# A change to a kernel

A Trainium2 kernel in raw Bass. Each change is traced through the code before it is run; then its result is given, and at the end why.

## The inputs

From the reference program:

~~~python
kernel_name = 'mk_lm_tower_d1_tok_ids1024_r4_ae53a8'
~~~

The reference program's inputs, by name, type and shape:

~~~text
x: int32 [16, 128]
mask_BS_i1_0: int32 [16, 128]
L0_tok_emb: float32 [28, 256]
L0_tok_pca_lookup: float32 [28, 20]
L0_tok_proj_w: float32 [20, 256]
L0_tok_proj_b: float32 [256]
L0_tok_fus_w: float32 [512, 256]
L0_tok_fus_b: float32 [256]
L0_tok_ln_g: float32 [256]
L0_tok_ln_b: float32 [256]
L0_attn_Wq: float32 [256, 256]
L0_attn_Wv: float32 [256, 256]
L0_attn_q_norm_w: float32 [16, 16]
L0_attn_v_norm_w: float32 [16, 16]
L0_ffn_w1: float32 [1024, 256]
L0_ffn_conv_w: float32 [1024, 1, 3]
L0_ffn_conv_b: float32 [1024]
L0_ffn_w2: float32 [256, 1024]
~~~

## The kernel

This version passes the check below. Parts that the changes do not touch are left out, as marked.

~~~python
import concourse.bass as bass
from concourse import mybir
from contextlib import ExitStack
F32 = mybir.dt.float32
F16 = mybir.dt.float16
I32 = mybir.dt.int32
I8 = mybir.dt.int8
ALU = mybir.AluOpType
ACT = mybir.ActivationFunctionType
AX = mybir.AxisListType
B, T, D = 16, 128, 256
V, PCA = 28, 20
NH, DH = 16, 16
HID = 1024
U = 2
NP = B // U
KC = D // 128
NJ = HID // 128
C = T // 2
NG = 4
EPS = 1e-5
RMS_EPS = 1e-8
XS = 256.0
QMAX = 127.0
ROUND = 1.5 * 2.0 ** 23
def lm_tower_kernel(nc, ids, mask, embT, pcaT, projwT, projb, fusw, fusb, ln_g, ln_b,
                    wqT, wvT, qw, vw, w1T, convw, convb, w2T, out):
    ctx = ExitStack()
    with ctx:
        def sb(name, shape, dt=F32):
            return ctx.enter_context(nc.sbuf_tensor(name, shape, dt))
        def pb(name):
            return ctx.enter_context(nc.psum_tensor(name, [128, 512], F32))
        def sem(name):
            return ctx.enter_context(nc.semaphore(name))
# ... lines 36 to 68 left out
        cw_x = sb("cw_x", [128, NJ, 3])
        cb_s = sb("cb_s", [128, NJ])
# ... lines 71 to 76 left out
        parity = sb("parity", [128, 2])
# ... lines 78 to 83 left out
        sq_junk = sb("sq_junk", [128, D])
        ssf = sb("ssf", [128, U])
# ... lines 86 to 88 left out
        mv1 = sb("mv1", [128, U, 2])
        var1 = sb("var1", [128, U])
        rstd1 = sb("rstd1", [128, U])
        X = sb("X", [128, U, D])
        XT = sb("XT", [128, KC, U, T])
        KM = sb("KM", [128, KC * U * 2, 2, C])
        QT = sb("QT", [128, KC, U, T])
        QP = sb("QP", [128, KC * U, NG, T])
        Qsq = sb("Qsq", [128, KC, U, T])
        Vsq = sb("Vsq", [128, U * D])
        ss = sb("ss", [128, 64])
        ssv = sb("ssv", [128, 64])
        sneg = sb("sneg", [128, 64])
        rsq = sb("rsq", [128, 64])
        rr = sb("rr", [128, 64])
        Vn = sb("Vn", [128, U, D])
        VD = sb("VD", [128, U, 2, D])
        BD = sb("BD", [128, U * KC, 128])
        ST = [sb(f"ST{k}", [128, 512]) for k in range(KC)]
# ... lines 108 to 119 left out
        adeq = sb("adeq", [128, U])
        xq8 = sb("xq8", [128, U, D], I8)
        xs = sb("xs", [128, 2, U, D], F16)
        xsT = sb("xsT", [128, 2 * U * KC * 128], F16)
        xsT_v = xsT[:, :].rearrange("p (h u k t) -> p h u k t", h=2, u=U, k=KC)
        hid = sb("hid", [128, NJ, U, T])
        mx = sb("mx", [128, 2, U * T])
        mx1 = sb("mx1", [128, U * T])
        hmax = sb("hmax", [128, U])
        hmc = sb("hmc", [128, U])
# ... lines 130 to 132 left out
        rb = sb("rb", [128, U * T])
        hq = sb("hq", [128, NJ, U, T], F16)
        y = sb("y", [128, U, D])
        PA = [pb("PA0"), pb("PA1")]
        PS = [pb("PS0"), pb("PS1")]
        PO = pb("PO")
        HB = [pb("PH0"), pb("PH1")]
        PY = pb("PY")
        def hidps(j):
            return HB[j % 2][:, 0:U * T]
        def stream(g, u):
            return h[:, bass.ds(g * (U * D) + u * D, D)]
        hid_f = hid[:, :, :, :].rearrange("p j u t -> p (j u t)")
        hq_f = hq[:, :, :, :].rearrange("p j u t -> p (j u t)")
        ld_ids, ld_tab, ld_tab2, ld_att, ld_w1, ld_w2, ld_small = (sem(n) for n in (
            "ld_ids", "ld_tab", "ld_tab2", "ld_att", "ld_w1", "ld_w2", "ld_small"))
        pool_c = sem("pool_c")
# ... lines 150 to 157 left out
        fused_ps, ssf_ok, rstd0_v, rstd0_ok = sem("fused_ps"), sem("ssf_ok"), sem("rstd0_v"), sem("rstd0_ok")
        h1_ok, bn1_ok, mv1_ok, rstd1_v, rstd1_ok = (sem(n) for n in (
            "h1_ok", "bn1_ok", "mv1_ok", "rstd1_v", "rstd1_ok"))
        bn1_seen, bn2_seen, sp_seen = sem("bn1_seen"), sem("bn2_seen"), sem("sp_seen")
        x_ok, xt_ps, xt_ok, km_ok = sem("x_ok"), sem("xt_ps"), sem("xt_ok"), sem("km_ok")
        qt_ps, v_ps, qt_ok, qsq_ok, vsq_ok = sem("qt_ps"), sem("v_ps"), sem("qt_ok"), sem("qsq_ok"), sem("vsq_ok")
        ssq_ps, ss_ok = sem("ssq_ps"), sem("ss_ok")
        rr_c = sem("rr_c")
        qp_ok, vn_ok, vd_ok = sem("qp_ok"), sem("vn_ok"), sem("vd_ok")
        state_ps, bd_ok, s_ps, st_ok, av_ps = sem("state_ps"), sem("bd_ok"), sem("s_ps"), sem("st_ok"), sem("av_ps")
        o1_ok, o2_ok, h2_ok = sem("o1_ok"), sem("o2_ok"), sem("h2_ok")
# ... lines 169 to 171 left out
        xq_ok, xs_hi, xs_ok, xst_ps, xst_ok = (sem(n) for n in ("xq_ok", "xs_hi", "xs_ok", "xst_ps", "xst_ok"))
        h_ps, tap1_ok, tap0_ok, conv_ok, silu_ok = (sem(n) for n in (
            "h_ps", "tap1_ok", "tap0_ok", "conv_ok", "silu_ok"))
        mx_c, mx_ok, mt_ps = sem("mx_c"), sem("mx_ok"), sem("mt_ps")
        b_c = sem("b_c")
        rb_ps, rb_ok, hs_ok, hq_ok, y_ps, y_ok, out_done = (sem(n) for n in (
            "rb_ps", "rb_ok", "hs_ok", "hq_ok", "y_ps", "y_ok", "out_done"))
        def wait(eng, s, value):
            if not (isinstance(value, int) and value <= 0):
                eng.wait_ge(s, value)
        def pipeline(eng, step):
            def pair(n):
                return n if 0 <= n < NP else None
            for n in range(3):
                step(pair(n), pair(n - 1), pair(n - 2), pair(n - 3))
            with eng.Fori(3, NP) as n:
                step(n, n - 1, n - 2, n - 3)
            for n in range(NP, NP + 3):
                step(pair(n), pair(n - 1), pair(n - 2), pair(n - 3))
        def on(stage, g, *part):
            if g is not None:
                stage(g, *part)
        block = ctx.enter_context(nc.Block())
# ... lines 195 to 217 left out
            def features(g):
                wait(sp, fused_ps, 2 * g)
                sp.sem_inc(sp_seen, 1)
                if isinstance(g, int) and g == 0:
                    wait(sp, feat_ok, 128)
                sp.dma_start(feat_p[:, :], feat[:, bass.ds(g * (U * T), U * T)]).then_inc(featp_ok, 16)
# ... lines 224 to 243 left out
            def store(g):
                wait(sp, y_ok, g + 1)
                sp.dma_start(out[bass.ds(g * U, U), :, :].rearrange("b t d -> t b d"),
                             y[:, :, :]).then_inc(out_done, 16)
            def step(a, b, c, d):
                on(features, a)
                on(spread_q, a)
                on(store, d)
                on(spread_v, a)
# ... lines 253 to 255 left out
        def _(pool):
# ... lines 257 to 275 left out
            def inv_root0(g):
                wait(pool, ssf_ok, 2 * g + 2)
                wait(pool, h1_ok, 2 * g)
                nc.gpsimd.tensor_tensor(var0[:, :], ssf[:, :], epsf[:, :], ALU.add).then_inc(rstd0_v, 1)
                wait(pool, rstd0_v, g + 1)
                nc.gpsimd.tensor_tensor(rstd0[:, :], var0[:, :], neghalf[:, 0:U], ALU.pow).then_inc(rstd0_ok, 1)
            def inv_root1(g):
                wait(pool, mv1_ok, 2 * g + 2)
                wait(pool, x_ok, g)
                nc.gpsimd.tensor_tensor(var1[:, :], mv1[:, :, 1], epsf[:, :], ALU.add).then_inc(rstd1_v, 1)
                wait(pool, rstd1_v, g + 1)
                nc.gpsimd.tensor_tensor(rstd1[:, :], var1[:, :], neghalf[:, 0:U], ALU.pow).then_inc(rstd1_ok, 1)
# ... lines 288 to 297 left out
            def inv_root2(g):
# ... lines 299 to 301 left out
                wait(pool, rstd2_v, g + 1)
                nc.gpsimd.tensor_tensor(rstd2[:, :], var2[:, :], neghalf[:, 0:U], ALU.pow).then_inc(rstd2_ok, 1)
            def quantise(g, c):
                if c == 0:
                    wait(pool, rb_ok, g + 1)
                part = hid[:, 2 * c:2 * c + 2, :, :].rearrange("p j u t -> p j (u t)")
                nc.gpsimd.tensor_tensor(part, part, rb[:, None, :].to_broadcast([128, 2, U * T]), ALU.mult
                                        ).then_inc(hs_ok, 1)
            def step(a, b, c, d):
                on(quantise, d, 0)
                on(quantise, d, 1)
                on(inv_root0, a)
                on(quantise, d, 2)
                on(inv_root1, a)
                on(quantise, d, 3)
                on(residual, b)
                on(inv_root2, b)
            pipeline(pool, step)
        @block.scalar
        def _(act):
            for dst, src in ((embT_s[:, :, :], embT.rearrange("(k p) v -> p k v", p=128)),
# ... lines 323 to 330 left out
            act.wait_ge(pf_ps, 1)
            nc.scalar.activation(pf_s[:, :], PA[0][0:PCA, 0:D], ACT.Copy).then_inc(pf_ok, 1)
            act.wait_ge(pool_c, 8)
            nc.scalar.activation(ident16[:, :], ident[:, :], ACT.Copy).then_inc(pf_ok, 1)
            def squares0(g):
                for u in range(U):
                    wait(act, fused_ps, 2 * g + u + 1)
                    wait(act, rstd0_v, g)
                    wait(act, ssf_ok, 2 * g + u)
                    nc.scalar.activation(sq_junk[:, :], PA[u][:, 0:D], ACT.Square, scale=D ** -0.5,
                                         accum_out=ssf[:, u:u + 1]).then_inc(ssf_ok, 1)
            def take_xt(g):
                wait(act, xt_ps, g + 1)
                wait(act, v_ps, g)
                wait(act, km_ok, g)
                nc.scalar.activation(XT[:, :, :, :].rearrange("p k u t -> p (k u t)"), PA[0][:, :],
                                     ACT.Copy).then_inc(xt_ok, 1)
            def take_q(g):
                if isinstance(g, int) and g == 0:
                    wait(act, ld_att, 64)
                wait(act, qt_ps, g + 1)
                wait(act, qp_ok, 64 * g)
                wait(act, av_ps, 4 * g)
                for k in range(KC):
                    ins = nc.scalar.activation(QT[:, k, :, :].rearrange("p u t -> p (u t)"),
                                               PA[1][:, k * U * T:(k + 1) * U * T], ACT.Copy,
                                               scale=qw_s[:, k:k + 1])
                ins.then_inc(qt_ok, 1)
                wait(act, ssq_ps, g)
                nc.scalar.activation(Qsq[:, :, :, :].rearrange("p k u t -> p (k u t)"), PA[1][:, :],
                                     ACT.Square, scale=DH ** -0.5).then_inc(qsq_ok, 1)
            def square_v(g):
                wait(act, v_ps, g + 1)
                wait(act, ss_ok, 2 * g)
                nc.scalar.activation(Vsq[:, :], PA[0][:, :], ACT.Square, scale=DH ** -0.5).then_inc(vsq_ok, 1)
            def take_xs(g):
                wait(act, xst_ps, g + 1)
                wait(act, h_ps, 8 * g)
                nc.scalar.activation(xsT[:, :], PS[0][:, :].bitcast(F16), ACT.Copy).then_inc(xst_ok, 1)
            def tap1(g, j):
                if isinstance(g, int) and g == 0 and j == 0:
                    wait(act, w_ok, 3)
                wait(act, hq_ok, 4 * g + j // 2 - 3)
                wait(act, h_ps, 8 * g + j + 1)
                nc.scalar.activation(hid[:, j, :, :].rearrange("p u t -> p (u t)"), hidps(j), ACT.Identity,
                                     bias=cb_s[:, j:j + 1], scale=cw_x[:, j, 1:2]).then_inc(tap1_ok, 1)
            def silu(g, c):
                wait(act, conv_ok, 8 * g + 2 * c + 2)
                part = hid_f[:, c * 512:(c + 1) * 512]
                nc.scalar.activation(part, part, ACT.Silu).then_inc(silu_ok, 1)
            def take_rb(g):
                wait(act, rb_ps, g + 1)
                nc.scalar.activation(rb[:, :], PY[:, 256:512], ACT.Copy).then_inc(rb_ok, 1)
            w_junk = hid_f[:, :]
            def weight_sums():
                act.wait_ge(ld_w1, 16)
                nc.scalar.activation(w_junk, w1_s[:, :], ACT.Abs, accum_out=wabs[:, 0:1]).then_inc(wabs_ok, 1)
                act.wait_ge(ld_w2, 16)
                act.wait_ge(wabs_ok, 1)
                nc.scalar.activation(w_junk, w2_s[:, :], ACT.Abs, accum_out=wabs[:, 1:2]).then_inc(wabs_ok, 1)
            def step(a, b, c, d):
                on(take_rb, d)
                on(tap1, c, 0)
                on(squares0, a)
                on(tap1, c, 1)
                on(tap1, c, 2)
                on(tap1, c, 3)
                on(silu, c, 0)
                on(take_xt, a)
                on(tap1, c, 4)
                on(tap1, c, 5)
                on(silu, c, 1)
                on(take_q, a)
                on(square_v, a)
                if isinstance(a, int) and a == 0:
                    weight_sums()
                on(tap1, c, 6)
                on(tap1, c, 7)
                on(silu, c, 2)
                on(silu, c, 3)
                on(take_xs, b)
            pipeline(act, step)
        @block.tensor
        def _(pe):
# ... lines 415 to 437 left out
            def transpose_x(g):
                wait(pe, x_ok, g + 1)
                for k in range(KC):
                    for u in range(U):
                        at = (k * U + u) * T
                        ins = nc.tensor.transpose(PA[0][:, at:at + T], X[:, u, k * 128:(k + 1) * 128], ident[:, :])
                ins.then_inc(xt_ps, 1)
            def project(g):
                if isinstance(g, int) and g == 0:
                    wait(pe, ld_att, 64)
                wait(pe, xt_ok, g + 1)
                wait(pe, h1_ok, 2 * g + 2)
                for m in range(KC):
                    for k in range(KC):
                        ins = nc.tensor.matmul(PA[1][:, m * U * T:(m + 1) * U * T],
                                               wq_s[:, k, m * 128:(m + 1) * 128],
                                               XT[:, k, :, :].rearrange("p u t -> p (u t)"),
                                               start=(k == 0), stop=(k == KC - 1))
                ins.then_inc(qt_ps, 1)
                for u in range(U):
                    for k in range(KC):
                        ins = nc.tensor.matmul(PA[0][:, u * D:(u + 1) * D], XT[:, k, u, :], wv_s[:, k, :],
                                               start=(k == 0), stop=(k == KC - 1))
                ins.then_inc(v_ps, 1)
# ... lines 462 to 546 left out
            def down(g):
                if isinstance(g, int) and g == 0:
                    wait(pe, w_ok, 2)
                wait(pe, hq_ok, 4 * g + 4)
                for u in range(U):
                    for j in range(NJ):
                        ins = nc.tensor.matmul(PY[:, u * D:(u + 1) * D], hq[:, j, u, :], w2q[:, j, :],
                                               start=(j == 0), stop=(j == NJ - 1))
                ins.then_inc(y_ps, 1)
            def weight_sums():
                pe.wait_ge(wabs_ok, 2)
                nc.tensor.matmul(PY[:, 0:2], ones[:, :], wabs[:, :], start=True, stop=True).then_inc(wsum_ps, 1)
            def step(a, b, c, d):
                on(scores, b, 0, 0)
                on(scores, b, 0, 1)
                on(state, b)
                on(spread_scale, d)
                on(fuse, a)
                on(attend, b, 0, 0)
                on(scores, b, 1, 0)
                on(hidden, c, 0)
                on(hidden, c, 1)
                on(attend, b, 0, 1)
                on(scores, b, 1, 1)
                on(hidden, c, 2)
                on(attend, b, 1, 0)
                on(attend, b, 1, 1)
                on(hidden, c, 3)
                on(transpose_x, a)
                on(hidden, c, 4)
                on(down, d)
                on(project, a)
                on(hidden, c, 5)
                on(hidden, c, 6)
                on(sum_q, a)
                on(hidden, c, 7)
                if isinstance(a, int) and a == 0:
                    weight_sums()
                on(turn_max, c)
                on(transpose_xs, b)
            pipeline(pe, step)
        @block.vector
        def _(dve):
# ... lines 590 to 600 left out
            def seqs(t):
                return t[:, :].rearrange("p (b t) -> p b t", b=4)
# ... lines 603 to 638 left out
            dve.wait_ge(dve_c, 18)
            dve.wait_ge(ld_tab2, 32)
            nc.vector.tensor_tensor(table[:, D:2 * D], table[:, 0:D], lng_b[:, :], ALU.mult).then_inc(tab_ok, 1)
            def ternary_weights():
                dve.wait_ge(wsum_ps, 1)
                nc.vector.tensor_scalar(wmean[:, :], PY[:, 0:2], 1.0 / (D * HID), 1e-5, ALU.mult, ALU.max
                                        ).then_inc(dve_c, 1)
                dve.wait_ge(dve_c, 19)
                nc.vector.reciprocal(winv[:, :], wmean[:, :]).then_inc(dve_c, 1)
                dve.wait_ge(dve_c, 20)
                dve.wait_ge(ld_small, 32)
                w1q_f = w1q[:, :, :].rearrange("p k n -> p (k n)")
                w2q_f = w2q[:, :, :].rearrange("p j n -> p (j n)")
                nc.vector.tensor_scalar(w8[:, :], w1_s[:, :], winv[:, 0:1], None, ALU.mult).then_inc(dve_c, 1)
                dve.wait_ge(dve_c, 21)
                nc.vector.tensor_scalar(w1q_f, w8[:, :], 1.0, -1.0, ALU.min, ALU.max).then_inc(w_ok, 1)
                dve.wait_ge(w_ok, 1)
                nc.vector.tensor_scalar(w8[:, :], w2_s[:, :], winv[:, 1:2], None, ALU.mult).then_inc(dve_c, 1)
                dve.wait_ge(dve_c, 22)
                nc.vector.tensor_scalar(w2q_f, w8[:, :], 1.0, -1.0, ALU.min, ALU.max).then_inc(w_ok, 1)
                nc.vector.tensor_scalar(cw_x[:, :, :].rearrange("p j n -> p (j n)"),
                                        cw_s[:, :, :].rearrange("p j n -> p (j n)"),
                                        wmean[:, 0:1], 1.0 / XS, ALU.mult, ALU.mult).then_inc(w_ok, 1)
            def embed(g):
                wait(dve, rstd0_ok, g + 1)
                for u in range(U):
                    nc.vector.scalar_tensor_tensor(out=stream(g, u), in0=PA[u][:, D:2 * D], scalar=rstd0[:, u:u + 1],
                                                   in1=lnb_b[:, :], op0=ALU.mult, op1=ALU.add).then_inc(h1_ok, 1)
                wait(dve, h1_ok, 2 * g + 2)
                dve.sem_inc(bn1_seen, 1)
                for u in range(U):
                    nc.vector.bn_stats(bst[:, u, :], stream(g, u)).then_inc(bn1_ok, 1)
                wait(dve, rstd1_v, g)
                for u in range(U):
                    wait(dve, bn1_ok, 2 * g + u + 1)
                    dve.sem_inc(bn1_seen, 1)
                    nc.vector.bn_aggr(mv1[:, u, :], bst[:, u, :]).then_inc(mv1_ok, 1)
            def normalise(g):
                wait(dve, rstd1_ok, g + 1)
                wait(dve, state_ps, g)
                for u in range(U):
                    ins = nc.vector.tensor_scalar(X[:, u, :], stream(g, u), mv1[:, u, 0:1], rstd1[:, u:u + 1],
                                                  ALU.subtract, ALU.mult)
                ins.then_inc(x_ok, 1)
            def split_parity(g):
                wait(dve, xt_ok, g + 1)
                wait(dve, s_ps, 4 * g)
                for r in range(2):
                    ins = nc.vector.tensor_scalar(KM[:, :, r, :],
                                                  XT[:, :, :, :].rearrange("p k u (b m) -> p (k u b) m", b=2),
                                                  parity[:, r:r + 1], None, ALU.mult)
                ins.then_inc(km_ok, 1)
            def sums(g):
                wait(dve, vsq_ok, g + 1)
                nc.vector.tensor_reduce(ss[:, 32:64], Vsq[:, :].rearrange("p (n e) -> p n e", e=DH),
                                        AX.X, ALU.add).then_inc(ss_ok, 1)
                wait(dve, ssq_ps, g + 1)
                nc.vector.tensor_copy(ss[:, 0:32], PA[1][:, 0:32]).then_inc(ss_ok, 1)
            def inv_roots_qv(g):
                wait(dve, ss_ok, 2 * g + 2)
                wait(dve, o1_ok, g)
                nc.vector.tensor_scalar(ssv[:, :], ss[:, :], RMS_EPS, None, ALU.add).then_inc(rr_c, 1)
                wait(dve, rr_c, 12 * g + 1)
                nc.vector.tensor_scalar(sneg[:, :], ssv[:, :], -0.5, None, ALU.mult).then_inc(rr_c, 1)
                nc.vector.tensor_scalar(rr[:, :].bitcast(I32), ssv[:, :].bitcast(I32), -0.5, float(0x5F3759DF),
                                        ALU.mult, ALU.add).then_inc(rr_c, 1)
                for n in range(3):
                    wait(dve, rr_c, 12 * g + 3 + 3 * n)
                    nc.vector.tensor_tensor(rsq[:, :], rr[:, :], rr[:, :], ALU.mult).then_inc(rr_c, 1)
                    wait(dve, rr_c, 12 * g + 4 + 3 * n)
                    nc.vector.tensor_tensor(rsq[:, :], rsq[:, :], sneg[:, :], ALU.mult).then_inc(rr_c, 1)
                    wait(dve, rr_c, 12 * g + 5 + 3 * n)
                    nc.vector.scalar_tensor_tensor(out=rr[:, :], in0=rsq[:, :], scalar=1.5, in1=rr[:, :],
                                                   op0=ALU.add, op1=ALU.mult).then_inc(rr_c, 1)
            def scale_v(g):
                wait(dve, rr_c, 12 * g + 12)
                wait(dve, vd_ok, 64 * g)
                nc.vector.tensor_tensor(Vn[:, :, :].rearrange("p u (n e) -> p (u n) e", e=DH),
                                        PA[0][:, :].rearrange("p (n e) -> p n e", e=DH),
                                        rr[:, 32:64, None].to_broadcast([128, 32, DH]), ALU.mult).then_inc(vn_ok, 1)
# ... lines 719 to 742 left out
                    wait(dve, bn2_ok, 2 * g + u + 1)
                    dve.sem_inc(bn2_seen, 1)
                    nc.vector.bn_aggr(mv2[:, u, :], bst2[:, u, :]).then_inc(mv2_ok, 1)
            def quantise_x(g):
                wait(dve, rstd2_ok, g + 1)
                for u in range(U):
                    nc.vector.tensor_scalar(xn[:, u, :], stream(g, u), mv2[:, u, 0:1],
                                            rstd2[:, u:u + 1], ALU.subtract, ALU.mult).then_inc(xn_ok, 1)
                wait(dve, xn_ok, 2 * g + 2)
                nc.vector.tensor_reduce(amax[:, :], xn[:, :, :], AX.X, ALU.max, apply_absolute_value=True
                                        ).then_inc(a_c, 1)
                wait(dve, a_c, 5 * g + 1)
                nc.vector.tensor_scalar(amc[:, :], amax[:, :], 1e-5, None, ALU.max).then_inc(a_c, 1)
                wait(dve, a_c, 5 * g + 2)
                nc.vector.reciprocal(ainv[:, :], amc[:, :]).then_inc(a_c, 1)
                nc.vector.tensor_scalar(adeq[:, :], amc[:, :], 1.0 / QMAX, XS, ALU.mult, ALU.mult).then_inc(a_c, 1)
                wait(dve, a_c, 5 * g + 4)
                nc.vector.tensor_scalar(ascale[:, :], ainv[:, :], QMAX, None, ALU.mult).then_inc(a_c, 1)
                wait(dve, a_c, 5 * g + 5)
                for u in range(U):
                    nc.vector.tensor_scalar(xq8[:, u, :], xn[:, u, :], ascale[:, u:u + 1], None, ALU.mult
                                            ).then_inc(xq_ok, 1)
                wait(dve, xst_ps, g)
                for u in range(U):
                    wait(dve, xq_ok, 2 * g + u + 1)
                    nc.vector.tensor_scalar(xs[:, 0, u, :], xq8[:, u, :], adeq[:, u:u + 1], None, ALU.mult
                                            ).then_inc(xs_hi, 1)
                for u in range(U):
                    wait(dve, xs_hi, 2 * g + u + 1)
                    nc.vector.scalar_tensor_tensor(out=xs[:, 1, u, :], in0=xq8[:, u, :], scalar=adeq[:, u:u + 1],
                                                   in1=xs[:, 0, u, :], op0=ALU.mult, op1=ALU.subtract
                                                   ).then_inc(xs_ok, 1)
            def conv(g, j):
                wait(dve, tap1_ok, 8 * g + j + 1)
                ps = hidps(j).rearrange("p (u t) -> p u t", u=U)
                nc.vector.scalar_tensor_tensor(out=hid[:, j, :, 1:T], in0=ps[:, :, 0:T - 1], scalar=cw_x[:, j, 0:1],
                                               in1=hid[:, j, :, 1:T], op0=ALU.mult, op1=ALU.add).then_inc(tap0_ok, 1)
                wait(dve, tap0_ok, 8 * g + j + 1)
                nc.vector.scalar_tensor_tensor(out=hid[:, j, :, 0:T - 1], in0=ps[:, :, 1:T], scalar=cw_x[:, j, 2:3],
                                               in1=hid[:, j, :, 0:T - 1], op0=ALU.mult, op1=ALU.add
                                               ).then_inc(conv_ok, 1)
            def hid_max(g, c):
                wait(dve, silu_ok, 4 * g + 2 * c + 2)
                if c == 0:
                    wait(dve, mx_ok, g)
                nc.vector.tensor_reduce(mx[:, c, :],
                                        hid[:, 4 * c:4 * c + 4, :, :].rearrange("p j u t -> p (u t) j"),
                                        AX.X, ALU.max, apply_absolute_value=True).then_inc(mx_c, 1)
                if c == 1:
                    wait(dve, mx_c, 2 * g + 2)
                    wait(dve, mt_ps, g)
                    nc.vector.tensor_tensor(mx1[:, :], mx[:, 0, :], mx[:, 1, :], ALU.max).then_inc(mx_ok, 1)
            def hid_scales(g):
# ... lines 796 to 802 left out
                wait(dve, b_c, 5 * g + 3)
                nc.vector.tensor_scalar(hscale[:, :], hinv[:, :], QMAX, None, ALU.mult).then_inc(b_c, 1)
                nc.vector.tensor_scalar(hdeq[:, :], hmc[:, :], wmean[:, 1:2], 1.0 / QMAX, ALU.mult, ALU.mult
                                        ).then_inc(b_c, 1)
            def round_hid(g, c):
                wait(dve, hs_ok, 4 * g + c + 1)
                if c == 0:
                    wait(dve, y_ps, g)
                nc.vector.tensor_scalar(hq_f[:, c * 512:(c + 1) * 512], hid_f[:, c * 512:(c + 1) * 512],
                                        ROUND, ROUND, ALU.add, ALU.subtract).then_inc(hq_ok, 1)
            def finish(g):
                wait(dve, y_ps, g + 1)
                wait(dve, b_c, 5 * g + 5)
                wait(dve, out_done, 16 * g)
                for u in range(U):
                    ins = nc.vector.scalar_tensor_tensor(
                        out=y[:, u, :], in0=PY[:, u * D:(u + 1) * D], scalar=hdeq[:, u:u + 1],
                        in1=stream(g, u), op0=ALU.mult, op1=ALU.add)
                ins.then_inc(y_ok, 1)
            def step(a, b, c, d):
                on(mask_scores, b, 0, 0)
                on(mask_scores, b, 0, 1)
                on(mask_state, b)
                on(round_hid, d, 0)
                on(mask_scores, b, 1, 0)
                on(round_hid, d, 1)
                on(conv, c, 0)
                on(mask_scores, b, 1, 1)
                on(embed, a)
                on(round_hid, d, 2)
                on(conv, c, 1)
                on(conv, c, 2)
                on(scale_out, b)
                on(round_hid, d, 3)
                on(conv, c, 3)
                on(normalise, a)
                on(conv, c, 4)
                on(moments2, b)
                on(split_parity, a)
                on(conv, c, 5)
                on(hid_max, c, 0)
                on(finish, d)
                on(quantise_x, b)
                on(conv, c, 6)
                on(sums, a)
                on(inv_roots_qv, a)
                on(scale_v, a)
                on(conv, c, 7)
                if isinstance(a, int) and a == 0:
                    ternary_weights()
                on(hid_max, c, 1)
                on(hid_scales, c)
            pipeline(dve, step)
_INS = ["ids", "mask", "embT", "pcaT", "projwT", "projb", "fusw", "fusb", "ln_g", "ln_b",
        "wqT", "wvT", "qw", "vw", "w1T", "convw", "convb", "w2T"]
def kernel(x, mask_BS_i1_0, L0_tok_emb, L0_tok_pca_lookup, L0_tok_proj_w, L0_tok_proj_b, L0_tok_fus_w,
# ... lines 859 to 880 left out
    for name in _INS:
        arr = np.ascontiguousarray(data[name])
        arrays[f"in_{name}_dram"] = arr
        args.append(nc.dram_tensor(f"in_{name}_dram", arr.shape, mybir.dt.from_np(arr.dtype),
                                   kind="ExternalInput").ap())
    args.append(nc.dram_tensor("out_0_dram", (B, T, D), F32, kind="ExternalOutput").ap())
# ... lines 887 to 890 left out
~~~

## The check

Each version is built for the chip and then run in the instruction-level simulator with its race detector on. The run must end, and the outputs must be finite and agree with the reference within bounds. A version can fail by a data race, a semaphore race, a deadlock, NaN or inf, wrong values, a read of memory that it has not written, or a refusal by the build. The simulator fills memory that was never written with NaN and refuses most reads of bytes that still belong to an earlier tile.

## Change 1, to the kernel above

~~~diff
--- before.py
+++ after.py
@@ -89,6 +89,7 @@
         mv1 = sb("mv1", [128, U, 2])
         var1 = sb("var1", [128, U])
         rstd1 = sb("rstd1", [128, U])
+        shift1 = sb("shift1", [128, U])
         X = sb("X", [128, U, D])
         XT = sb("XT", [128, KC, U, T])
         KM = sb("KM", [128, KC * U * 2, 2, C])
@@ -123,6 +124,8 @@
         xsT = sb("xsT", [128, 2 * U * KC * 128], F16)
         xsT_v = xsT[:, :].rearrange("p (h u k t) -> p h u k t", h=2, u=U, k=KC)
         hid = sb("hid", [128, NJ, U, T])
+        tap = sb("tap", [128, 2, 2, U, T])
+        hs = sb("hs", [128, NJ, U, T])
         mx = sb("mx", [128, 2, U * T])
         mx1 = sb("mx1", [128, U * T])
         hmax = sb("hmax", [128, U])
@@ -143,6 +146,7 @@
         def stream(g, u):
             return h[:, bass.ds(g * (U * D) + u * D, D)]
         hid_f = hid[:, :, :, :].rearrange("p j u t -> p (j u t)")
+        hs_f = hs[:, :, :, :].rearrange("p j u t -> p (j u t)")
         hq_f = hq[:, :, :, :].rearrange("p j u t -> p (j u t)")
         ld_ids, ld_tab, ld_tab2, ld_att, ld_w1, ld_w2, ld_small = (sem(n) for n in (
             "ld_ids", "ld_tab", "ld_tab2", "ld_att", "ld_w1", "ld_w2", "ld_small"))
@@ -158,6 +162,7 @@
         fused_ps, ssf_ok, rstd0_v, rstd0_ok = sem("fused_ps"), sem("ssf_ok"), sem("rstd0_v"), sem("rstd0_ok")
         h1_ok, bn1_ok, mv1_ok, rstd1_v, rstd1_ok = (sem(n) for n in (
             "h1_ok", "bn1_ok", "mv1_ok", "rstd1_v", "rstd1_ok"))
+        shift1_ok, rnd_ok = sem("shift1_ok"), sem("rnd_ok")
         bn1_seen, bn2_seen, sp_seen = sem("bn1_seen"), sem("bn2_seen"), sem("sp_seen")
         x_ok, xt_ps, xt_ok, km_ok = sem("x_ok"), sem("xt_ps"), sem("xt_ok"), sem("km_ok")
         qt_ps, v_ps, qt_ok, qsq_ok, vsq_ok = sem("qt_ps"), sem("v_ps"), sem("qt_ok"), sem("qsq_ok"), sem("vsq_ok")
@@ -182,9 +187,9 @@
         def pipeline(eng, step):
             def pair(n):
                 return n if 0 <= n < NP else None
-            for n in range(3):
+            for n in range(4):
                 step(pair(n), pair(n - 1), pair(n - 2), pair(n - 3))
-            with eng.Fori(3, NP) as n:
+            with eng.Fori(4, NP) as n:
                 step(n, n - 1, n - 2, n - 3)
             for n in range(NP, NP + 3):
                 step(pair(n), pair(n - 1), pair(n - 2), pair(n - 3))
@@ -304,18 +309,28 @@
             def quantise(g, c):
                 if c == 0:
                     wait(pool, rb_ok, g + 1)
-                part = hid[:, 2 * c:2 * c + 2, :, :].rearrange("p j u t -> p j (u t)")
-                nc.gpsimd.tensor_tensor(part, part, rb[:, None, :].to_broadcast([128, 2, U * T]), ALU.mult
+                wait(pool, hq_ok, 4 * g + c - 3)
+                nc.gpsimd.tensor_tensor(hs[:, 2 * c:2 * c + 2, :, :].rearrange("p j u t -> p j (u t)"),
+                                        hid[:, 2 * c:2 * c + 2, :, :].rearrange("p j u t -> p j (u t)"),
+                                        rb[:, None, :].to_broadcast([128, 2, U * T]), ALU.mult
                                         ).then_inc(hs_ok, 1)
+            def add_tap(g, c):
+                wait(pool, conv_ok, 8 * g + 2 * c + 2)
+                part = hid[:, 2 * c:2 * c + 2, :, 1:T]
+                nc.gpsimd.tensor_tensor(part, part, tap[:, c % 2, :, :, 0:T - 1], ALU.add).then_inc(tap0_ok, 1)
             def step(a, b, c, d):
                 on(quantise, d, 0)
+                on(add_tap, c, 0)
                 on(quantise, d, 1)
                 on(inv_root0, a)
                 on(quantise, d, 2)
+                on(add_tap, c, 1)
                 on(inv_root1, a)
                 on(quantise, d, 3)
                 on(residual, b)
+                on(add_tap, c, 2)
                 on(inv_root2, b)
+                on(add_tap, c, 3)
             pipeline(pool, step)
         @block.scalar
         def _(act):
@@ -332,17 +347,29 @@
             nc.scalar.activation(pf_s[:, :], PA[0][0:PCA, 0:D], ACT.Copy).then_inc(pf_ok, 1)
             act.wait_ge(pool_c, 8)
             nc.scalar.activation(ident16[:, :], ident[:, :], ACT.Copy).then_inc(pf_ok, 1)
-            def squares0(g):
-                for u in range(U):
-                    wait(act, fused_ps, 2 * g + u + 1)
-                    wait(act, rstd0_v, g)
-                    wait(act, ssf_ok, 2 * g + u)
-                    nc.scalar.activation(sq_junk[:, :], PA[u][:, 0:D], ACT.Square, scale=D ** -0.5,
-                                         accum_out=ssf[:, u:u + 1]).then_inc(ssf_ok, 1)
+            def squares0(g, u):
+                wait(act, fused_ps, 2 * g + u + 1)
+                wait(act, rstd0_v, g)
+                wait(act, ssf_ok, 2 * g + u)
+                nc.scalar.activation(sq_junk[:, :], PA[u][:, 0:D], ACT.Square, scale=D ** -0.5,
+                                     accum_out=ssf[:, u:u + 1]).then_inc(ssf_ok, 1)
+            def normalise(g):
+                wait(act, shift1_ok, g + 1)
+                wait(act, state_ps, g)
+                for u in range(U):
+                    ins = nc.scalar.activation(X[:, u, :], stream(g, u), ACT.Identity,
+                                               bias=shift1[:, u:u + 1], scale=rstd1[:, u:u + 1])
+                ins.then_inc(x_ok, 1)
+            def split_parity(g):
+                wait(act, xt_ps, g + 1)
+                wait(act, s_ps, 4 * g)
+                for r in range(2):
+                    ins = nc.scalar.activation(KM[:, :, r, :], PA[0][:, :].rearrange("p (n m) -> p n m", m=C),
+                                               ACT.Copy, scale=parity[:, r:r + 1])
+                ins.then_inc(km_ok, 1)
             def take_xt(g):
                 wait(act, xt_ps, g + 1)
                 wait(act, v_ps, g)
-                wait(act, km_ok, g)
                 nc.scalar.activation(XT[:, :, :, :].rearrange("p k u t -> p (k u t)"), PA[0][:, :],
                                      ACT.Copy).then_inc(xt_ok, 1)
             def take_q(g):
@@ -356,6 +383,8 @@
                                                PA[1][:, k * U * T:(k + 1) * U * T], ACT.Copy,
                                                scale=qw_s[:, k:k + 1])
                 ins.then_inc(qt_ok, 1)
+            def square_q(g):
+                wait(act, qt_ps, g + 1)
                 wait(act, ssq_ps, g)
                 nc.scalar.activation(Qsq[:, :, :, :].rearrange("p k u t -> p (k u t)"), PA[1][:, :],
                                      ACT.Square, scale=DH ** -0.5).then_inc(qsq_ok, 1)
@@ -363,21 +392,38 @@
                 wait(act, v_ps, g + 1)
                 wait(act, ss_ok, 2 * g)
                 nc.scalar.activation(Vsq[:, :], PA[0][:, :], ACT.Square, scale=DH ** -0.5).then_inc(vsq_ok, 1)
+            def xs_high(g, u):
+                wait(act, xq_ok, 2 * g + u + 1)
+                wait(act, xst_ps, g)
+                nc.scalar.activation(xs[:, 0, u, :], xq8[:, u, :], ACT.Copy, scale=adeq[:, u:u + 1]
+                                     ).then_inc(xs_hi, 1)
             def take_xs(g):
                 wait(act, xst_ps, g + 1)
                 wait(act, h_ps, 8 * g)
                 nc.scalar.activation(xsT[:, :], PS[0][:, :].bitcast(F16), ACT.Copy).then_inc(xst_ok, 1)
-            def tap1(g, j):
+            def taps(g, j):
                 if isinstance(g, int) and g == 0 and j == 0:
                     wait(act, w_ok, 3)
-                wait(act, hq_ok, 4 * g + j // 2 - 3)
                 wait(act, h_ps, 8 * g + j + 1)
+                wait(act, hs_ok, 4 * g + j // 2 - 3)
                 nc.scalar.activation(hid[:, j, :, :].rearrange("p u t -> p (u t)"), hidps(j), ACT.Identity,
-                                     bias=cb_s[:, j:j + 1], scale=cw_x[:, j, 1:2]).then_inc(tap1_ok, 1)
+                                     bias=cb_s[:, j:j + 1], scale=cw_x[:, j, 1:2])
+                wait(act, tap0_ok, 4 * g + j // 2 - 1)
+                nc.scalar.activation(tap[:, j // 2 % 2, j % 2, :, :].rearrange("p u t -> p (u t)"), hidps(j),
+                                     ACT.Copy, scale=cw_x[:, j, 0:1]).then_inc(tap1_ok, 1)
             def silu(g, c):
-                wait(act, conv_ok, 8 * g + 2 * c + 2)
+                wait(act, tap0_ok, 4 * g + c + 1)
                 part = hid_f[:, c * 512:(c + 1) * 512]
                 nc.scalar.activation(part, part, ACT.Silu).then_inc(silu_ok, 1)
+            def round_hid(g, c):
+                wait(act, hs_ok, 4 * g + c + 1)
+                part = hs_f[:, c * 512:(c + 1) * 512]
+                nc.scalar.activation(part, part, ACT.Copy, bias=ROUND).then_inc(rnd_ok, 1)
+                if c == 0:
+                    wait(act, y_ps, g)
+                wait(act, rnd_ok, 4 * g + c + 1)
+                nc.scalar.activation(hq_f[:, c * 512:(c + 1) * 512], part, ACT.Copy, bias=-ROUND
+                                     ).then_inc(hq_ok, 1)
             def take_rb(g):
                 wait(act, rb_ps, g + 1)
                 nc.scalar.activation(rb[:, :], PY[:, 256:512], ACT.Copy).then_inc(rb_ok, 1)
@@ -390,24 +436,34 @@
                 nc.scalar.activation(w_junk, w2_s[:, :], ACT.Abs, accum_out=wabs[:, 1:2]).then_inc(wabs_ok, 1)
             def step(a, b, c, d):
                 on(take_rb, d)
-                on(tap1, c, 0)
-                on(squares0, a)
-                on(tap1, c, 1)
-                on(tap1, c, 2)
-                on(tap1, c, 3)
+                on(taps, c, 0)
+                on(squares0, a, 0)
+                on(squares0, a, 1)
+                on(taps, c, 1)
+                on(round_hid, d, 0)
+                on(taps, c, 2)
+                on(round_hid, d, 1)
                 on(silu, c, 0)
+                on(taps, c, 3)
+                on(round_hid, d, 2)
+                on(normalise, a)
+                on(round_hid, d, 3)
+                on(silu, c, 1)
+                on(taps, c, 4)
                 on(take_xt, a)
-                on(tap1, c, 4)
-                on(tap1, c, 5)
-                on(silu, c, 1)
+                on(split_parity, a)
+                on(taps, c, 5)
                 on(take_q, a)
+                on(silu, c, 2)
+                on(square_q, a)
                 on(square_v, a)
                 if isinstance(a, int) and a == 0:
                     weight_sums()
-                on(tap1, c, 6)
-                on(tap1, c, 7)
-                on(silu, c, 2)
+                on(taps, c, 6)
+                on(taps, c, 7)
                 on(silu, c, 3)
+                on(xs_high, b, 0)
+                on(xs_high, b, 1)
                 on(take_xs, b)
             pipeline(act, step)
         @block.tensor
@@ -442,7 +498,7 @@
                         at = (k * U + u) * T
                         ins = nc.tensor.transpose(PA[0][:, at:at + T], X[:, u, k * 128:(k + 1) * 128], ident[:, :])
                 ins.then_inc(xt_ps, 1)
-            def project(g):
+            def project_q(g):
                 if isinstance(g, int) and g == 0:
                     wait(pe, ld_att, 64)
                 wait(pe, xt_ok, g + 1)
@@ -454,6 +510,8 @@
                                                XT[:, k, :, :].rearrange("p u t -> p (u t)"),
                                                start=(k == 0), stop=(k == KC - 1))
                 ins.then_inc(qt_ps, 1)
+            def project_v(g):
+                wait(pe, km_ok, g + 1)
                 for u in range(U):
                     for k in range(KC):
                         ins = nc.tensor.matmul(PA[0][:, u * D:(u + 1) * D], XT[:, k, u, :], wv_s[:, k, :],
@@ -575,7 +633,8 @@
                 on(transpose_x, a)
                 on(hidden, c, 4)
                 on(down, d)
-                on(project, a)
+                on(project_q, a)
+                on(project_v, a)
                 on(hidden, c, 5)
                 on(hidden, c, 6)
                 on(sum_q, a)
@@ -664,6 +723,7 @@
                 for u in range(U):
                     nc.vector.scalar_tensor_tensor(out=stream(g, u), in0=PA[u][:, D:2 * D], scalar=rstd0[:, u:u + 1],
                                                    in1=lnb_b[:, :], op0=ALU.mult, op1=ALU.add).then_inc(h1_ok, 1)
+            def moments1(g):
                 wait(dve, h1_ok, 2 * g + 2)
                 dve.sem_inc(bn1_seen, 1)
                 for u in range(U):
@@ -673,41 +733,34 @@
                     wait(dve, bn1_ok, 2 * g + u + 1)
                     dve.sem_inc(bn1_seen, 1)
                     nc.vector.bn_aggr(mv1[:, u, :], bst[:, u, :]).then_inc(mv1_ok, 1)
-            def normalise(g):
+            def shift(g):
                 wait(dve, rstd1_ok, g + 1)
-                wait(dve, state_ps, g)
-                for u in range(U):
-                    ins = nc.vector.tensor_scalar(X[:, u, :], stream(g, u), mv1[:, u, 0:1], rstd1[:, u:u + 1],
-                                                  ALU.subtract, ALU.mult)
-                ins.then_inc(x_ok, 1)
-            def split_parity(g):
-                wait(dve, xt_ok, g + 1)
-                wait(dve, s_ps, 4 * g)
-                for r in range(2):
-                    ins = nc.vector.tensor_scalar(KM[:, :, r, :],
-                                                  XT[:, :, :, :].rearrange("p k u (b m) -> p (k u b) m", b=2),
-                                                  parity[:, r:r + 1], None, ALU.mult)
-                ins.then_inc(km_ok, 1)
-            def sums(g):
+                wait(dve, x_ok, g)
+                nc.vector.scalar_tensor_tensor(out=shift1[:, :], in0=mv1[:, :, 0], scalar=-1.0, in1=rstd1[:, :],
+                                               op0=ALU.mult, op1=ALU.mult).then_inc(shift1_ok, 1)
+            def sum_v(g):
                 wait(dve, vsq_ok, g + 1)
                 nc.vector.tensor_reduce(ss[:, 32:64], Vsq[:, :].rearrange("p (n e) -> p n e", e=DH),
                                         AX.X, ALU.add).then_inc(ss_ok, 1)
+            def take_sums(g):
                 wait(dve, ssq_ps, g + 1)
                 nc.vector.tensor_copy(ss[:, 0:32], PA[1][:, 0:32]).then_inc(ss_ok, 1)
-            def inv_roots_qv(g):
-                wait(dve, ss_ok, 2 * g + 2)
-                wait(dve, o1_ok, g)
-                nc.vector.tensor_scalar(ssv[:, :], ss[:, :], RMS_EPS, None, ALU.add).then_inc(rr_c, 1)
-                wait(dve, rr_c, 12 * g + 1)
-                nc.vector.tensor_scalar(sneg[:, :], ssv[:, :], -0.5, None, ALU.mult).then_inc(rr_c, 1)
-                nc.vector.tensor_scalar(rr[:, :].bitcast(I32), ssv[:, :].bitcast(I32), -0.5, float(0x5F3759DF),
-                                        ALU.mult, ALU.add).then_inc(rr_c, 1)
-                for n in range(3):
-                    wait(dve, rr_c, 12 * g + 3 + 3 * n)
+            def inv_roots_qv(g, n):
+                if n == 0:
+                    wait(dve, ss_ok, 2 * g + 2)
+                    wait(dve, o1_ok, g)
+                    nc.vector.tensor_scalar(ssv[:, :], ss[:, :], RMS_EPS, None, ALU.add).then_inc(rr_c, 1)
+                    nc.vector.tensor_scalar(sneg[:, :], ss[:, :], -0.5, -0.5 * RMS_EPS, ALU.mult, ALU.add
+                                            ).then_inc(rr_c, 1)
+                    wait(dve, rr_c, 12 * g + 1)
+                    nc.vector.tensor_scalar(rr[:, :].bitcast(I32), ssv[:, :].bitcast(I32), -0.5, float(0x5F3759DF),
+                                            ALU.mult, ALU.add).then_inc(rr_c, 1)
+                else:
+                    wait(dve, rr_c, 12 * g + 3 * n)
                     nc.vector.tensor_tensor(rsq[:, :], rr[:, :], rr[:, :], ALU.mult).then_inc(rr_c, 1)
-                    wait(dve, rr_c, 12 * g + 4 + 3 * n)
+                    wait(dve, rr_c, 12 * g + 3 * n + 1)
                     nc.vector.tensor_tensor(rsq[:, :], rsq[:, :], sneg[:, :], ALU.mult).then_inc(rr_c, 1)
-                    wait(dve, rr_c, 12 * g + 5 + 3 * n)
+                    wait(dve, rr_c, 12 * g + 3 * n + 2)
                     nc.vector.scalar_tensor_tensor(out=rr[:, :], in0=rsq[:, :], scalar=1.5, in1=rr[:, :],
                                                    op0=ALU.add, op1=ALU.mult).then_inc(rr_c, 1)
             def scale_v(g):
@@ -743,14 +796,16 @@
                     wait(dve, bn2_ok, 2 * g + u + 1)
                     dve.sem_inc(bn2_seen, 1)
                     nc.vector.bn_aggr(mv2[:, u, :], bst2[:, u, :]).then_inc(mv2_ok, 1)
-            def quantise_x(g):
+            def normalise2(g):
                 wait(dve, rstd2_ok, g + 1)
                 for u in range(U):
                     nc.vector.tensor_scalar(xn[:, u, :], stream(g, u), mv2[:, u, 0:1],
                                             rstd2[:, u:u + 1], ALU.subtract, ALU.mult).then_inc(xn_ok, 1)
+            def maxima_x(g):
                 wait(dve, xn_ok, 2 * g + 2)
                 nc.vector.tensor_reduce(amax[:, :], xn[:, :, :], AX.X, ALU.max, apply_absolute_value=True
                                         ).then_inc(a_c, 1)
+            def scales_x(g):
                 wait(dve, a_c, 5 * g + 1)
                 nc.vector.tensor_scalar(amc[:, :], amax[:, :], 1e-5, None, ALU.max).then_inc(a_c, 1)
                 wait(dve, a_c, 5 * g + 2)
@@ -758,29 +813,22 @@
                 nc.vector.tensor_scalar(adeq[:, :], amc[:, :], 1.0 / QMAX, XS, ALU.mult, ALU.mult).then_inc(a_c, 1)
                 wait(dve, a_c, 5 * g + 4)
                 nc.vector.tensor_scalar(ascale[:, :], ainv[:, :], QMAX, None, ALU.mult).then_inc(a_c, 1)
+            def quantise_x(g):
                 wait(dve, a_c, 5 * g + 5)
                 for u in range(U):
                     nc.vector.tensor_scalar(xq8[:, u, :], xn[:, u, :], ascale[:, u:u + 1], None, ALU.mult
                                             ).then_inc(xq_ok, 1)
-                wait(dve, xst_ps, g)
-                for u in range(U):
-                    wait(dve, xq_ok, 2 * g + u + 1)
-                    nc.vector.tensor_scalar(xs[:, 0, u, :], xq8[:, u, :], adeq[:, u:u + 1], None, ALU.mult
-                                            ).then_inc(xs_hi, 1)
-                for u in range(U):
-                    wait(dve, xs_hi, 2 * g + u + 1)
-                    nc.vector.scalar_tensor_tensor(out=xs[:, 1, u, :], in0=xq8[:, u, :], scalar=adeq[:, u:u + 1],
-                                                   in1=xs[:, 0, u, :], op0=ALU.mult, op1=ALU.subtract
-                                                   ).then_inc(xs_ok, 1)
+            def xs_low(g, u):
+                wait(dve, xs_hi, 2 * g + u + 1)
+                nc.vector.scalar_tensor_tensor(out=xs[:, 1, u, :], in0=xq8[:, u, :], scalar=adeq[:, u:u + 1],
+                                               in1=xs[:, 0, u, :], op0=ALU.mult, op1=ALU.subtract
+                                               ).then_inc(xs_ok, 1)
             def conv(g, j):
                 wait(dve, tap1_ok, 8 * g + j + 1)
-                ps = hidps(j).rearrange("p (u t) -> p u t", u=U)
-                nc.vector.scalar_tensor_tensor(out=hid[:, j, :, 1:T], in0=ps[:, :, 0:T - 1], scalar=cw_x[:, j, 0:1],
-                                               in1=hid[:, j, :, 1:T], op0=ALU.mult, op1=ALU.add).then_inc(tap0_ok, 1)
-                wait(dve, tap0_ok, 8 * g + j + 1)
-                nc.vector.scalar_tensor_tensor(out=hid[:, j, :, 0:T - 1], in0=ps[:, :, 1:T], scalar=cw_x[:, j, 2:3],
-                                               in1=hid[:, j, :, 0:T - 1], op0=ALU.mult, op1=ALU.add
-                                               ).then_inc(conv_ok, 1)
+                nc.vector.scalar_tensor_tensor(out=hid[:, j, :, 0:T - 1],
+                                               in0=hidps(j).rearrange("p (u t) -> p u t", u=U)[:, :, 1:T],
+                                               scalar=cw_x[:, j, 2:3], in1=hid[:, j, :, 0:T - 1],
+                                               op0=ALU.mult, op1=ALU.add).then_inc(conv_ok, 1)
             def hid_max(g, c):
                 wait(dve, silu_ok, 4 * g + 2 * c + 2)
                 if c == 0:
@@ -804,12 +852,6 @@
                 nc.vector.tensor_scalar(hscale[:, :], hinv[:, :], QMAX, None, ALU.mult).then_inc(b_c, 1)
                 nc.vector.tensor_scalar(hdeq[:, :], hmc[:, :], wmean[:, 1:2], 1.0 / QMAX, ALU.mult, ALU.mult
                                         ).then_inc(b_c, 1)
-            def round_hid(g, c):
-                wait(dve, hs_ok, 4 * g + c + 1)
-                if c == 0:
-                    wait(dve, y_ps, g)
-                nc.vector.tensor_scalar(hq_f[:, c * 512:(c + 1) * 512], hid_f[:, c * 512:(c + 1) * 512],
-                                        ROUND, ROUND, ALU.add, ALU.subtract).then_inc(hq_ok, 1)
             def finish(g):
                 wait(dve, y_ps, g + 1)
                 wait(dve, b_c, 5 * g + 5)
@@ -823,31 +865,36 @@
                 on(mask_scores, b, 0, 0)
                 on(mask_scores, b, 0, 1)
                 on(mask_state, b)
-                on(round_hid, d, 0)
+                on(conv, c, 0)
+                on(conv, c, 1)
                 on(mask_scores, b, 1, 0)
-                on(round_hid, d, 1)
-                on(conv, c, 0)
+                on(conv, c, 2)
                 on(mask_scores, b, 1, 1)
                 on(embed, a)
-                on(round_hid, d, 2)
-                on(conv, c, 1)
-                on(conv, c, 2)
+                on(moments1, a)
+                on(conv, c, 3)
                 on(scale_out, b)
-                on(round_hid, d, 3)
-                on(conv, c, 3)
-                on(normalise, a)
+                on(shift, a)
                 on(conv, c, 4)
                 on(moments2, b)
-                on(split_parity, a)
                 on(conv, c, 5)
                 on(hid_max, c, 0)
                 on(finish, d)
+                on(normalise2, b)
+                on(maxima_x, b)
+                on(scales_x, b)
                 on(quantise_x, b)
                 on(conv, c, 6)
-                on(sums, a)
-                on(inv_roots_qv, a)
+                on(sum_v, a)
+                on(take_sums, a)
+                on(inv_roots_qv, a, 0)
+                on(xs_low, b, 0)
+                on(inv_roots_qv, a, 1)
+                on(xs_low, b, 1)
+                on(inv_roots_qv, a, 2)
+                on(conv, c, 7)
+                on(inv_roots_qv, a, 3)
                 on(scale_v, a)
-                on(conv, c, 7)
                 if isinstance(a, int) and a == 0:
                     ternary_weights()
                 on(hid_max, c, 1)
~~~

### Trace

1. Hunks in order.
- Buffers: `shift1` [128,2] F32; `tap` [128,2,2,U,T], 4096 bytes a partition; `hs` [128,NJ,U,T], 8192 bytes; view `hs_f`.
- Semaphores `shift1_ok` and `rnd_ok`. `pipeline` unrolls four steps, and the Fori runs 4..7.
- Pool: `quantise` writes `hs` from `hid`; new `add_tap` adds `tap` into `hid[...,1:T]` and increments `tap0_ok`, four per group instead of eight.
- ACT: `squares0` split by u; `normalise`, `split_parity`, `xs_high` and `round_hid` arrive from DVE; `tap1` becomes `taps`; `silu` waits `tap0_ok`; `square_q` is split off; step reordered.
- PE: `project` becomes `project_q` and `project_v`, the latter waiting `km_ok`.
- DVE: `embed`, the sums, `inv_roots_qv` and `quantise_x` are split; `shift` and `xs_low` are added; `conv` keeps one tap; step reordered.

2. Does the pipeline still cover every group? NP = 8: n = 0..3 unrolled, 4..7 looped, 8..10 drained. Each stage meets g = 0..7 once.

3. `hs` reuse. `quantise(g,c)` waits `hq_ok, 4 * g + c - 3`. The earlier reader `round_hid(g-1,c)` makes `hq_ok` equal 4(g-1)+c+1 = 4g+c-3. For g=0 the value is at most 0 and is skipped; for g=4, c=2 it is 15, the right trip. The chunk, two j's times 256 columns, equals the 512 of `hs_f`. Closed.

4. `hid` and `tap` reuse. `taps(g,j)` waits `hs_ok, 4 * g + j // 2 - 3`, which is `quantise(g-1, j//2)` done reading `hid`. The tap slot is c%2, last read by add_tap number 4g+c-2, count 4g+c-1, which matches `tap0_ok, 4 * g + j // 2 - 1`. For g=0, j=4 this is 1, `add_tap(0,0)`. The first read of `tap` follows `conv_ok`, which follows `tap1_ok`, put on the tap write itself. `conv` writes `hid[...,0:T-1]` before `add_tap` writes `hid[...,1:T]`, ordered by `conv_ok, 8 * g + 2 * c + 2`. Does `conv` collide with ACT on the HB bank? `tap1_ok` sits on the second ACT read, and the Trainium skill's PSUM page describes the ScalarE and VectorE queues as strict FIFO. No collision is visible; the waits of `hidden` are left out.

5. `split_parity` on ACT reads `PA[0]` as (n m), m = 64, n = 8. The transposes land at `(k * U + u) * T`, so n = (k,u,b) agrees with KM. `project_v` overwrites PA0 only after `km_ok, g + 1`, and `project_q` touches PA1. The removed `wait(act, km_ok, g)` in `take_xt` protected XT from a DVE reader that no longer exists; PE readers are covered by `v_ps`. The setup of `parity` is left out.

6. `normalise` on ACT: X = h·rstd + shift, with shift = -mean·rstd. `shift` waits `x_ok, g` before rewriting `shift1`, and `inv_root1` waits `x_ok, g` before rewriting `rstd1`. Values agree with the old form.

7. `inv_roots_qv` counts: n=0 gives 1, 2, 3; n=1 waits 3, 4, 5 and ends at 6; n=2 ends at 9; n=3 ends at 12. `scale_v` waits 12g+12. `sneg` = -0.5·ss - 0.5·eps equals the old value. Closed by the arithmetic.

8. `round_hid` on ACT adds ROUND, writes FP32 `hs`, waits `rnd_ok` at 4g+c+1, then adds -ROUND into F16 `hq`. The operands are SBUF with a constant bias; the intermediate is stored as fp32, so rounding is kept. `y_ps, g` still guards `hq` for c == 0, and the engine's order covers later chunks.

9. Queue orders in the first part of a full step. DVE now does conv 0 and 1 before `mask_scores(b,1,0)`. PE issues `hidden` 0 and 1 before `attend(b,0,1)`, so no printed line requires the later mask first. ACT `round_hid(d,1)` needs `quantise(d,1)`, behind `add_tap(c,0)`, which needs conv 0 and 1, hence taps 0 and 1, both earlier on ACT. `shift(a)` needs `inv_root1`, behind `add_tap(c,1)`, needing conv 2 and 3, both earlier on DVE. `taps(c,5)` needs `hidden` 5, behind `project_v`, whose `km_ok` ACT raises earlier. No cycle so far.

10. Tail of the step. Does `xs_low` ever wait for something behind itself? DVE order:
 `on(inv_roots_qv, a, 0)`, `on(xs_low, b, 0)`, `on(inv_roots_qv, a, 1)`, `on(xs_low, b, 1)`, `on(inv_roots_qv, a, 2)`, `on(conv, c, 7)`.
 `xs_low(g,u)` begins `wait(dve, xs_hi, 2 * g + u + 1)`. The only printed increment of `xs_hi` is now `xs_high` on ACT. ACT order:
 `on(taps, c, 6)`, `on(taps, c, 7)`, `on(silu, c, 3)`, `on(xs_high, b, 0)`, `on(xs_high, b, 1)`.
 `silu(g,3)` begins `wait(act, tap0_ok, 4 * g + c + 1)`, i.e. 4g+4. That increment is Pool's `add_tap(g,3)`, after `wait(pool, conv_ok, 8 * g + 8)`. The eighth `conv_ok` of the group comes from `conv(g,7)`, which stands behind `xs_low` on DVE.

11. Real numbers. n=0: b and c are None, no problem. n=1: b=0, c=None, so `silu` and `conv` are absent; ACT reaches `xs_high(0,0)` after `xq_ok` 1, and `xs_hi` reaches 2. n=2: a=2, b=1, c=0. DVE has issued conv(0,0) to conv(0,6), so `conv_ok` is at most 7, and it blocks at `xs_low(1,0)`, needing `xs_hi` ≥ 3 while it is 2. ACT is at `silu(0,3)`, needing `tap0_ok` ≥ 4; Pool has at most 3 and stands at `add_tap(0,3)`, needing `conv_ok` ≥ 8. `conv(0,7)` cannot issue.

12. Could another instruction feed one of those counts? `tap0_ok` was incremented in the old `conv`, and the diff removes that; the new increment is `add_tap` alone. `conv_ok` is raised once per `conv`, `xs_hi` once per `xs_high`. The left-out stages are not lines of these semaphores as far as the print shows. In the old version `xs[:, 0]` was made on DVE inside `quantise_x`, so this cross-engine edge is new. The Trainium skill's architecture page gives each engine its own instruction stream and program counter, with semaphores the only link, so nothing lets DVE go past its wait.

13. Remaining places. `adeq` and `xq8` are rewritten only after DVE's own `xs_low` has waited for `xs_high`; `xs_high` waits `xst_ps, g` before overwriting `xs`. int8 into an ACT Copy with a [128,1] scale writes F16 in SBUF. Growth of about 12 KiB cannot be totalled with declarations left out.

14. Weighing. The data orders traced hold. The cycle DVE `xs_low(1,0)` → ACT `xs_high(1,0)` behind `silu(0,3)` → Pool `add_tap(0,3)` → DVE `conv(0,7)` is certain on every schedule at n=2, from printed lines only. No earlier fault was found in n = 0 or 1. The forecast is a deadlock.

Verdict before the run: it deadlocks (chance of passing: 3 in 100).

### Result

The version deadlocked.

~~~text
DeadlockException: Deadlock detected!
simulate(): machine quiescent with 26 timeline(s) still parked — deadlock:
  core 0 I-128: parked on SemWait { wait: SyncWait { sync_type: semaphore, id: 148, ant_name: Some("vn_ok"), wait_mode: sem_ge_imm, wait_value: Some(3), wait_reg: None }, receive_overhead_ns: 0 }
  core 0 I-1331: parked on SemWait { wait: SyncWait { sync_type: semaphore, id: 175, ant_name: Some("mx_ok"), wait_mode: sem_ge_imm, wait_value: Some(1), wait_reg: None }, receive_overhead_ns: 29 }
  core 0 I-2244: parked on SemWait { wait: SyncWait { sync_type: semaphore, id: 165, ant_name: Some("xs_hi"), wait_mode: sem_ge_imm, wait_value: Some(3), wait_reg: None }, receive_overhead_ns: 7 }
[cut]
~~~

## Trying a fix

Step 10 found this fault: I-2244, parked on `xs_hi` for 3, is its `xs_low(1,0)`; `mx_ok` for 1 is likely a consequence. The visible message is cut. `xs_high` must precede `silu(c,3)`; moving it keeps DVE's interleaving.

~~~diff
--- before.py
+++ after.py
@@ -462,7 +462,7 @@
                 on(taps, c, 6)
                 on(taps, c, 7)
-                on(silu, c, 3)
                 on(xs_high, b, 0)
                 on(xs_high, b, 1)
+                on(silu, c, 3)
                 on(take_xs, b)
             pipeline(act, step)
~~~

`xs_high(b)` now needs only `xq_ok`, whose DVE producer precedes `conv(c,6)`, and the previous group's `xst_ps`. `taps(c,7)` ahead of it needs `hidden` 7, behind `sum_q`, whose squares ACT makes earlier. So DVE passes `xs_low`, reaches `conv(c,7)`, and frees Pool and `silu(c,3)`. No count changes. The remaining risk is a race or another cycle in later steps, when `d` is active, or in left-out waits; the printed orders show none. Chance of passing: 85 in 100.

The patched version passed the check.

The run confirms that issuing `xs_high` earlier cures the deadlock under the check; the patched version was not run on a chip. "`xs_high` must precede `silu(c,3)`" is too strong: by the printed orders, `conv(c,7)` ahead of both `xs_low` calls would also break the cycle, though no run tested that. With the patch, `silu(c,3)` now stands behind ACT's wait for `quantise_x(b)`.

## Why change 1 failed

A wait ends only if nothing ahead of its increment, on that queue or through others, needs work behind the wait. The rule follows from the code's waits and the page that step 12 cites. Before the change, `quantise_x` raised `xs_hi` on DVE ahead of its waits for that count. A chip would hang too, as the Trainium skill's hang page lists unsatisfiable semaphore waits (not run).

The trace in hindsight. The forecast of the trace was right. Steps 10 and 11 decided it, and their counts hold on recounting.

Step 12 rests partly on left-out stages for "not lines of these semaphores"; the parked wait agrees with it. Step 4 left the HB bank ordering to unseen lines of `hidden`, step 5 the setup of `parity`, and step 13 the space total. The patched version leaves all of those lines and buffers as the change made them, so its pass settles these doubts, for the simulator's check only.

To carry over. When a stage is split and part of it moves to another engine's queue, list what stands ahead of the new increment on that queue, and check that none of it depends, directly or through other engines, on work queued behind the waiting instruction.
